# A change to a kernel

A Trainium2 kernel in raw Bass. Each change is traced through the code before it is run; then its result is given, and at the end why.

## The inputs

From the reference program:

~~~python
kernel_name = 'mk_sandwich_d1_jaxref_r8_7156fe'
_drawn_inputs = setup_inputs
def setup_inputs(seed: int=0):
    np.random.seed(seed)
    _w = jnp.asarray
    def _L0_attn_setup():
        import jax, jax.numpy as jnp
        import numpy as np
        N_EMBD = 128
        N_HEAD = 16
        HEAD_SIZE = 64
        LN_EPS = 0.001
        key = jax.random.key(seed)
        ks = jax.random.split(key, 7)
        B, S, D, H, E = (4, 256, N_EMBD, N_HEAD, HEAD_SIZE)
        x = jax.random.normal(ks[0], (B, S, D), dtype=jnp.float32)
        scale = 1.0 / np.sqrt(D)
        Wq = jax.random.normal(ks[1], (H, D, E), dtype=jnp.float32) * scale
        Wk = jax.random.normal(ks[2], (H, D, E), dtype=jnp.float32) * scale
        Wv = jax.random.normal(ks[3], (H, D, E), dtype=jnp.float32) * scale
        Wo = jax.random.normal(ks[4], (H * E, D), dtype=jnp.float32) * scale
        gamma = jnp.ones((D,), dtype=jnp.float32)
        beta = jnp.zeros((D,), dtype=jnp.float32)
        return {'x': x, 'Wq': Wq, 'Wk': Wk, 'Wv': Wv, 'Wo': Wo, 'gamma': gamma, 'beta': beta}
    _L0_attn_in = _L0_attn_setup()
    def _L0_ffn_setup():
        import jax, jax.numpy as jnp
        import numpy as np
        S, B, H, F, E, K = (256, 4, 128, 512, 8, 2)
        key = jax.random.key(seed)
        k1, k2, k3, k4 = jax.random.split(key, 4)
        scale_h = 1.0 / np.sqrt(H)
        scale_f = 1.0 / np.sqrt(F)
        return {'x': jax.random.normal(k1, (S, B, H), dtype=jnp.float32), 'router_w': jax.random.normal(k2, (H, E), dtype=jnp.float32) * scale_h, 'w1': jax.random.normal(k3, (E, H, F), dtype=jnp.float32) * scale_h, 'w2': jax.random.normal(k4, (E, F, H), dtype=jnp.float32) * scale_f}
    _L0_ffn_in = _L0_ffn_setup()
    _d = {'L0_attn_x': _L0_attn_in['x'], 'L0_attn_Wq': _L0_attn_in['Wq'], 'L0_attn_Wk': _L0_attn_in['Wk'], 'L0_attn_Wv': _L0_attn_in['Wv'], 'L0_attn_Wo': _L0_attn_in['Wo'], 'L0_attn_gamma': _L0_attn_in['gamma'], 'L0_attn_beta': _L0_attn_in['beta'], 'L0_ffn_router_w': _L0_ffn_in['router_w'], 'L0_ffn_w1': _L0_ffn_in['w1'], 'L0_ffn_w2': _L0_ffn_in['w2']}
    _x0 = _d['L0_attn_x']
    _d['L0_attn_x'] = jax.random.normal(jax.random.fold_in(jax.random.key(seed), 1), (16, 256, 128), dtype=_x0.dtype)
    del _x0
    return _d
def setup_inputs(seed=0):
    import zlib
    import numpy as np
    out = dict(_drawn_inputs(seed))
    spreads = {'L0_attn_gamma': (1.0, 0.2), 'L0_attn_beta': (0.0, 0.1)}
    factors = {}
    for name, (base, spread) in spreads.items():
        noise = np.random.default_rng([zlib.crc32(name.encode()), seed]).standard_normal(out[name].shape)
        drawn = base * np.exp(spread * noise) if base else spread * noise
        out[name] = jnp.asarray(drawn.astype(out[name].dtype))
    for name, factor in factors.items():
        out[name] = (out[name] * factor).astype(out[name].dtype)
    return out
~~~

## The kernel

This version passes the check below. Parts that the changes do not touch are left out, as marked.

~~~python
from contextlib import ExitStack
import concourse.bass as bass
from concourse import mybir
ALU = mybir.AluOpType
ACT = mybir.ActivationFunctionType
F32 = mybir.dt.float32
F32R = mybir.dt.float32r
BF16 = mybir.dt.bfloat16
U32 = mybir.dt.uint32
I32 = mybir.dt.int32
AX_X = mybir.AxisListType.X
P = 128
LN_EPS = 1e-5
ATT_EPS = 1e-3
MASKED = -3.0e38
def sandwich_kernel(nc, x, wq, wk, wv, wo, gamma, beta, router_w, w1, w2, out):
    B, S, D = x.shape
    H, _, E = wq.shape
    NE, _, F = w1.shape
    T = S // P
    NP = H // 2
    NF = F // P
    NT = B * T
    GT = 4
    NG = NT // GT
    N = NT * P
    K = 2
    CAP = N + P
    TILES = K * NT + NE
    RING = 8
    REC = D + 4
    C_ID, C_GATE = D, D + 1
    SPARE = NE + TILES - K * NT
    assert (D, E, T, NP, F) == (P, P // 2, 2, 8, 512) and NT % GT == 0 and TILES % RING == 0
    x_tiles = x.rearrange("b (t p) d -> b p t d", p=P)
    sent = nc.dram_tensor("sent_rows", ((NE + 1) * CAP, REC), F32, kind="Internal").ap()
    back = nc.dram_tensor("expert_rows", (K * N + SPARE * P, D), F32, kind="Internal").ap()
    back_groups = back[0:K * N, :].rearrange("(r g k p) d -> r g p k d", r=K, k=GT, p=P)
    out_groups = out.rearrange("b (t p) d -> p (b t) d", p=P).rearrange("p (g k) d -> g p k d", k=GT)
    with ExitStack() as ctx:
        def sb(name, shape, dt=F32):
            return ctx.enter_context(nc.sbuf_tensor(name, shape, dt))
        def bank(name):
            return ctx.enter_context(nc.psum_tensor(name, [P, 512], F32))
        sems = {}
        def sem(name):
            if name not in sems:
                sems[name] = ctx.enter_context(nc.semaphore(name))
            return sems[name]
        wqk_in = sb("wqk_in", [P, 2, H, E])
        wq_in, wk_in = wqk_in[:, 0], wqk_in[:, 1]
        wqT = sb("wqT", [P, NP, P])
        wkT = sb("wkT", [P, NP, P])
        m_f = wqk_in[:].rearrange("p a h e -> p (a h e)").rearrange("p (h d) -> p h d", h=H)
        m_hi = sb("m_hi", [P, H, P], F32R)
# ... lines 56 to 58 left out
        wv_lo = sb("wv_lo", [P, H * E], F32R)
        wo_sb = sb("wo_sb", [P, NP, D])
        w1_in = sb("w1_in", [P, NE, F])
        w1_hi = sb("w1_hi", [P, NE, F], F32R)
# ... lines 63 to 69 left out
        mask = sb("mask", [P, P], BF16)
        half = sb("half", [P, GT])
        ln_eps = sb("ln_eps", [P, GT])
        att_eps = sb("att_eps", [P, GT])
        x_in = sb("x_in", [P, T, D])
        x_res = sb("x_res", [P, T, D])
        xn = sb("xn", [P, T, D])
        xn_res = sb("xn_res", [P, T, D])
        xt_st = sb("xt_st", [P, S])
        xt = sb("xt", [P, S])
        xt_hi = sb("xt_hi", [P, S], F32R)
        xt_lo = sb("xt_lo", [P, S], F32R)
        yq = sb("yq", [P, 2, S])
        v_sb = sb("v_sb", [P, T, H * E])
        prob = sb("prob", [P, 2, 2, 3 * P])
        nmax = sb("nmax", [P, 2, 4])
        den = sb("den", [P, 2, 4])
        rden = sb("rden", [P, 2, 4])
        pT0 = sb("pT0", [P, 2, S])
        pT1 = sb("pT1", [P, 2, P])
        hT = sb("hT", [P, S])
        x1 = sb("x1", [P, NT, D])
        att = sb("att", [P, T, D])
# ... lines 93 to 113 left out
        before = sb("before", [P, 2 * T * NE])
# ... lines 115 to 122 left out
        earlier = sb("earlier", [P, P], BF16)
# ... lines 124 to 147 left out
        S1 = [bank("S1a"), bank("S1b")]
        S0, PT0, PT1, O, M, A = (bank(n) for n in ("S0", "PT0", "PT1", "O", "M", "A"))
        y_mm, y_sb = sem("y_mm"), sem("y_sb")
        s1_mm, s0_mm = sem("s1_mm"), sem("s0_mm")
        mx1, mx0, ex1, ex0 = sem("mx1"), sem("mx0"), sem("ex1"), sem("ex0")
        rc, nrm = sem("rc"), sem("nrm")
        t0_mm, t1_mm = sem("t0_mm"), sem("t1_mm")
        pt0_sb, pt1_sb = sem("pt0_sb"), sem("pt1_sb")
        pv_mm, o_sb = sem("pv_mm"), sem("o_sb")
        got_ld = [sem(f"got_ld{k}") for k in range(RING)]
        back_st = [sem(f"back_st{k}") for k in range(RING)]
        zz_ld = [sem(f"zz_ld{k}") for k in range(4)]
        out_st = [sem(f"out_st{k}") for k in range(2)]
        v_mm, v_done = sem("v_mm"), sem("v_done")
        block = ctx.enter_context(nc.Block())
        LAG = 2
        def over_batches(body):
            def run(eng):
                for b in range(LAG + 1):
                    body(b)
                with eng.Fori(LAG + 1, B - 1) as b:
                    body(b)
                for b in range(B - 1, B + LAG):
                    body(b)
            return run
        def there(b, back=0):
            return not isinstance(b, int) or 0 <= b - back < B
        def at(b, n, size):
            return slice(b * n, b * n + size) if isinstance(b, int) else bass.ds(b * n, size)
# ... lines 177 to 196 left out
            def batch(b):
                if there(b, -1) and there(b):
                    sp.wait_ge(sem("xn_done"), b + 1)
                    sp.dma_start(x_in[:], x_tiles[b + 1]).then_inc(sem("x_in_ld"), 16)
                if there(b, 1):
                    if there(b, 2):
                        sp.wait_ge(sem("x1_done"), b - 1)
                    sp.dma_start(x_res[:], x_tiles[b - 1]).then_inc(sem("x_res_ld"), 16)
            over_batches(batch)(sp)
            def table_values(row, largest, why):
                return nc.values_load_multi_w_load_instructions(
                    row, engines=[mybir.EngineType.SP], min_val=0, max_val=largest,
                    skip_runtime_bounds_check_because=why)[1]
# ... lines 210 to 217 left out
            def load_tiles(it, first):
                rows = table_values(row_of[0:1, at(it, RING, RING)], NE * CAP + (SPARE - NE) * P,
                                    "a tile's rows are in its expert's region or the spare tiles after the last")
                for k in range(RING):
                    if not first:
                        sp.wait_ge(back_st[k], 16 * it)
                    sp.dma_start(got[:, k, :], sent[bass.ds(rows[k], P), :]).then_inc(got_ld[k], 16)
# ... lines 225 to 229 left out
            def load_results(g):
                for r in range(K):
                    sp.dma_start(zz[:, g % 4, r], back_groups[r, g]).then_inc(zz_ld[g % 4], 16)
# ... lines 233 to 242 left out
        def _(pe):
# ... lines 244 to 252 left out
            for h in range(H):
                r = E * (h % 2)
                last = mm((PT1, O, M, A)[h % 2 * 2 + h // 8][:, (h // 2 % 4) * P:(h // 2 % 4 + 1) * P],
                          wqT[r:r + E, h // 2, :], wkT[r:r + E, h // 2, :], start=True, stop=True)
            last.then_inc(sem("m_mm"), 1)
            def product3(dst, a_hi, a_lo, b_hi, b_lo, start=True):
                mm(dst, a_hi, b_hi, start=start, stop=False, skip_group_check=True)
                mm(dst, a_hi, b_lo, start=False, stop=False, skip_group_check=True)
                return mm(dst, a_lo, b_hi, start=False, stop=True, skip_group_check=True)
            def x_transpose(b):
                pe.wait_ge(sem("xn_done"), b + 1)
                for t in range(T):
                    last = nc.tensor.transpose(M[:, t * P:(t + 1) * P], xn[:, t, :], ident[:])
                last.then_inc(sem("xt_mm"), 1)
            def y_proj(c):
                for k in range(2):
                    h = 2 * c + k
                    last = product3(M[:, k * S:(k + 1) * S], m_hi[:, h, :], m_lo[:, h, :],
                                    xt_hi[:], xt_lo[:], start=(k == 0))
                last.then_inc(y_mm, 1)
            def v_proj(t, half_of_heads):
                cols = slice(half_of_heads * 512, half_of_heads * 512 + 512)
                ts = slice(t * P, (t + 1) * P)
                product3(M[:, :], xt_hi[:, ts], xt_lo[:, ts], wv_hi[:, cols], wv_lo[:, cols]).then_inc(v_mm, 1)
            def scores(c):
                bk = S1[c % 2]
                for k in range(2):
                    mm(bk[:, k * S:(k + 1) * S], yq[:, k, P:S], xt[:], start=(k == 0), stop=False,
                       skip_group_check=True)
                for k in range(2):
                    last = mm(bk[:, k * S + P:(k + 1) * S], ident_bf[:], mask[:], start=False, stop=True,
                              skip_group_check=True)
                last.then_inc(s1_mm, 1)
            def scores0():
                for k in range(2):
                    mm(S0[:, k * P:(k + 1) * P], yq[:, k, 0:P], xt[:, 0:P], start=(k == 0), stop=False,
                       skip_group_check=True)
                for k in range(2):
                    last = mm(S0[:, k * P:(k + 1) * P], ident_bf[:], mask[:], start=False, stop=True,
                              skip_group_check=True)
                last.then_inc(s0_mm, 1)
            def pv(c):
                for t, src, cols in ((0, pT0, slice(0, S)), (1, pT1, slice(P, S))):
                    for k in range(2):
                        h = 2 * c + k
                        last = mm(O[k * E:(k + 1) * E, cols], v_sb[:, t, h * E:(h + 1) * E], src[:, k, :],
                                  start=(t == 0), stop=(t == 1), skip_group_check=True)
                last.then_inc(pv_mm, 1)
            def w_o(c):
                for t in range(T):
                    last = mm(A[:, t * D:(t + 1) * D], hT[:, t * P:(t + 1) * P], wo_sb[:, c, :],
                              start=(c == 0 and t == 0), stop=(c == NP - 1), skip_group_check=True)
                if c == NP - 1:
                    last.then_inc(sem("wo_mm"), 1)
            def p_transpose(par):
                for k in range(2):
                    nc.tensor.transpose(PT0[:, k * S:k * S + P], prob[:, par, k, 0:P], ident[:])
                    last = nc.tensor.transpose(PT0[:, k * S + P:(k + 1) * S], prob[:, par, k, P:2 * P], ident[:])
                last.then_inc(t0_mm, 1)
                for k in range(2):
                    last = nc.tensor.transpose(PT1[:, k * P:(k + 1) * P], prob[:, par, k, 2 * P:3 * P], ident[:])
                last.then_inc(t1_mm, 1)
            pe.wait_ge(sem("m_ok"), 1)
            x_transpose(0)
            pe.wait_ge(sem("xt_split"), 1)
            pe.wait_ge(sem("m_split"), 1)
            y_proj(0)
            pe.wait_ge(sem("wv_ok"), 1)
            pe.wait_ge(y_sb, 1)
            v_proj(0, 0)
            pe.wait_ge(v_done, 1)
            v_proj(1, 0)
            pe.wait_ge(sem("xt_ok"), 1)
            pe.wait_ge(sem("mask_ok"), 1)
            scores(0)
            scores0()
            pe.wait_ge(v_done, 2)
            y_proj(1)
            pe.wait_ge(sem("wo_ld"), 16)
            def batch(b):
                for j in range(NP):
                    p = NP * b + j
                    first = isinstance(b, int) and b == 0
                    nxt = there(b) if j < NP - 1 else there(b, -1)
                    nxt2 = there(b) if j < NP - 2 else there(b, -1)
                    last1 = there(b, 1) if j < 1 else there(b)
                    last2 = there(b, 1) if j < 2 else there(b)
                    if nxt and there(b):
                        pe.wait_ge(y_sb, p + 2)
                        if j == NP - 1:
                            pe.wait_ge(sem("xt_ok"), b + 2)
                        if not (first and j == 0):
                            pe.wait_ge(ex1, p)
                        scores((j + 1) % 2)
                        pe.wait_ge(ex0, p + 1)
                        scores0()
                    if nxt2 and there(b):
                        if j in (0, 1, 2, 7) and not (first and j == 0):
                            pe.wait_ge(v_done, 4 * b + (5 if j == 7 else j + 2))
                        if j == 5 and there(b, -1):
                            pe.wait_ge(sem("xt_st"), b + 2)
                        if j == 6:
                            pe.wait_ge(sem("xt_split"), b + 2)
                        if there(b, 2):
                            if j == 3:
                                pe.wait_ge(sem("xfT_sb"), b - 1)
                            if j == 4:
                                pe.wait_ge(sem("lg_done"), b - 1)
                        y_proj((j + 2) % NP)
                    if last2:
                        pe.wait_ge(o_sb, p - 1)
                        if j == 2 and not first:
                            pe.wait_ge(sem("att_done"), b)
                        w_o((j - 2) % NP)
                    if last1:
                        pe.wait_ge(pt0_sb, p)
# ... lines 369 to 371 left out
                        if j == 1:
                            pe.wait_ge(v_done, 4 * b + 2)
                        if j == 5:
                            pe.wait_ge(v_done, 4 * b + 4)
                        pv((j - 1) % NP)
                    extra = there(b) and (j in (0, 1) or (j in (4, 6, 7) and there(b, -1)))
                    router = there(b, 2) and j in (2, 3)
                    if (extra or router) and nxt2 and there(b):
                        pe.wait_ge(y_sb, p + 3)
                    if extra:
                        if j in (0, 1):
                            v_proj(j, 1)
                        elif j == 4:
                            x_transpose(b + 1)
                        else:
                            v_proj(j - 6, 0)
                    if router and j == 2:
                        pe.wait_ge(sem("xf_done"), b - 1)
                        for t in range(T):
                            last = nc.tensor.transpose(M[:, t * P:(t + 1) * P], xf[:, t, :], ident[:])
                        last.then_inc(sem("xfT_mm"), 1)
                    if router and j == 3:
                        pe.wait_ge(sem("xfT_sb"), b - 1)
                        for t in range(T):
                            last = mm(M[:, t * NE:(t + 1) * NE], xfT[:, t * P:(t + 1) * P], rw_sb[:],
                                      start=(t == 0), stop=True, skip_group_check=True)
                        last.then_inc(sem("logit_mm"), 1)
                    if there(b):
# ... lines 400 to 403 left out
                    if there(b, 2) and j == 6:
                        if not there(b):
                            pe.wait_ge(pt1_sb, NP * B)
                            pe.wait_ge(sem("before_sb"), b - 2)
                        rows_before(b - 2)
                    if there(b):
                        p_transpose(j % 2)
            def rows_before(r):
                pe.wait_ge(sem("sel_ok"), r + 1)
                c = 2 * P
                groups = [(0, [(earlier, 0)]), (1, [(earlier, 1), (ones_bf, 0)]), (2, [(ones_bf, 0), (ones_bf, 1)])]
                for g, terms in groups:
                    for n, (lhs, t) in enumerate(terms):
                        last = mm(PT1[:, c + g * NE:c + (g + 1) * NE], lhs[:], sel_bf[:, t, :],
                                  start=(g == 0), stop=(n == len(terms) - 1), skip_group_check=True)
                last.then_inc(sem("before_mm"), 1)
# ... lines 420 to 428 left out
            def experts(it):
                return nc.values_load_multi_w_load_instructions(
                    expert_of[0:1, at(it, RING, RING + 2)], engines=[mybir.EngineType.PE], min_val=0,
                    max_val=(NE - 1) * F,
                    skip_runtime_bounds_check_because="the table's entries are clamped to the last expert")[1]
            def rows_T(n, k, it, first):
                pe.wait_ge(got_ld[k], 16 * (it + 1))
                if not first:
                    pe.wait_ge(sem("g_split"), n)
                nc.tensor.transpose(PT1[:, 0:P], got[:, k, 0:D], ident[:]).then_inc(sem("gT_mm"), 1)
            def up(n, k, e, first):
                pe.wait_ge(sem("g_split"), n + 1)
                if not first:
                    pe.wait_ge(sem("gelu"), n - 1)
                c = bass.ds(e, F)
                product3(up_bank[k % 2][:, :], gT_hi[:, k % 2, :], gT_lo[:, k % 2, :], w1h[:, c], w1l[:, c])\
                    .then_inc(sem("up_mm"), 1)
            def hidden_T(n, k, first):
                pe.wait_ge(sem("gelu"), n + 1)
                if not first:
                    pe.wait_ge(sem("hidT_sb"), n)
                for c in range(NF):
                    last = nc.tensor.transpose(PT0[:, c * P:(c + 1) * P], hid[:, k % 2, c * P:(c + 1) * P], ident[:])
                last.then_inc(sem("hidT_mm"), 1)
            def down(n, k, e, first):
                pe.wait_ge(sem("hidT_sb"), n + 1)
                if not first:
                    pe.wait_ge(sem("yo_done"), n - 1)
                w2_e = w2f[:, bass.ds(e, F)]
                for c in range(NF):
                    last = mm(out_bank[k % 2][:, 0:D], hidT[:, k % 2, c * P:(c + 1) * P], w2_e[:, c * D:(c + 1) * D], start=(c == 0), stop=(c == NF - 1))
                last.then_inc(sem("out_mm"), 1)
# ... lines 461 to 481 left out
        def _(dve):
            v = nc.vector
            def stats(kind, src, tiles, done):
                for t in range(tiles):
                    last = v.bn_stats(stat[kind][:, t, :], src[:, t, :])
                return last
            def moments(kind, tiles):
                for t in range(tiles):
                    last = v.bn_aggr(mv[kind][:, t, :], stat[kind][:, t, :])
                return last
            def normalise(kind, dst, src, tiles):
                for t in range(tiles):
                    last = v.tensor_scalar(dst[:, t, :], src[:, t, :], mv[kind][:, t, 0:1], rstd[kind][:, t:t + 1],
                                           ALU.subtract, ALU.mult)
                return last
            def layer_stats(kind, src, tiles, n):
                stats(kind, src, tiles, n)
                dve.drain()
                moments(kind, tiles).then_inc(sem(f"mv_{kind}"), 1)
            dve.wait_ge(sem("x_in_ld"), 16)
            layer_stats("x", x_in, T, 1)
            dve.wait_ge(sem("wT_mm"), 2)
            v.tensor_copy(wkT[:, 0:4, :], S0[:].rearrange("p (c d) -> p c d", c=4))
            v.tensor_copy(wkT[:, 4:8, :], PT0[:].rearrange("p (c d) -> p c d", c=4)).then_inc(sem("wT_sb"), 1)
            dve.wait_ge(sem("rstd_x"), 1)
            normalise("x", xn, x_in, T).then_inc(sem("xn_done"), 1)
            dve.wait_ge(sem("m_mm"), 1)
            for n, bk in enumerate((PT1, O, M, A)):
                last = v.tensor_scalar(m_f[:, 8 * (n % 2) + n // 2:8 * (n % 2) + 8:2, :], bk[:].rearrange("p (c d) -> p c d", c=4),
                                       float(E) ** -0.5, None, ALU.mult)
            last.then_inc(sem("m_ok"), 1)
            dve.wait_ge(sem("m_ok"), 1)
            v.tensor_copy(m_hi[:], m_f).then_inc(sem("w_hi"), 1)
            dve.wait_ge(sem("w_hi"), 1)
            v.tensor_tensor(m_lo[:], m_f, m_hi[:].bitcast(F32), ALU.subtract).then_inc(sem("m_split"), 1)
            dve.wait_ge(sem("wv_ld"), 16)
            v.tensor_copy(wv_hi[:], wv_in[:]).then_inc(sem("w_hi"), 1)
            dve.wait_ge(sem("w_hi"), 2)
            v.tensor_tensor(wv_lo[:], wv_in[:], wv_hi[:].bitcast(F32), ALU.subtract).then_inc(sem("wv_ok"), 1)
            def x_split(b):
                dve.wait_ge(sem("xt_st"), b + 1)
                v.tensor_copy(xt_hi[:], xt_st[:]).then_inc(sem("xt_h"), 1)
                dve.wait_ge(sem("xt_h"), b + 1)
                v.tensor_tensor(xt_lo[:], xt_st[:], xt_hi[:].bitcast(F32), ALU.subtract).then_inc(sem("xt_split"), 1)
            def maxima(p, par):
                dve.wait_ge(s1_mm, p + 1)
                v.tensor_reduce(nmax[:, par, 0:2], S1[par][:].rearrange("p (k t) -> p k t", k=2), AX_X, ALU.max,
                                negate=True).then_inc(mx1, 1)
                dve.wait_ge(s0_mm, p + 1)
                v.tensor_reduce(nmax[:, par, 2:4], S0[:, 0:2 * P].rearrange("p (k t) -> p k t", k=2), AX_X, ALU.max,
                                negate=True).then_inc(mx0, 1)
            x_split(0)
            dve.wait_ge(sem("xt_split"), 1)
            v.tensor_copy(xt[:], xt_st[:]).then_inc(sem("xt_ok"), 1)
            maxima(0, 0)
            def batch(b):
                for j in range(NP):
                    p = NP * b + j
                    par = j % 2
                    if there(b):
                        dve.wait_ge(ex0, p + 1)
                        v.reciprocal(rden[:, par, :], den[:, par, :]).then_inc(rc, 1)
                        dve.wait_ge(rc, p + 1)
                        for k in range(2):
                            v.tensor_scalar(prob[:, par, k, P:3 * P], prob[:, par, k, P:3 * P],
                                            rden[:, par, k:k + 1], None, ALU.mult)
                            q = v.tensor_scalar(prob[:, par, k, 0:P], prob[:, par, k, 0:P],
                                                rden[:, par, 2 + k:3 + k], None, ALU.mult)
                        q.then_inc(nrm, 1)
                        if j < NP - 1 or there(b, -1):
                            maxima(p + 1, (j + 1) % 2)
                    if there(b, 1):
                        tail(b - 1, j)
                    if there(b) and there(b, -1):
                        ahead(b + 1, j)
                    if there(b, 2):
                        router(b - 2, j)
                    if there(b, 2) and j == NP - 1:
                        dispatch(b - 2)
                    if there(b, 2) and j == 6:
                        if there(b):
                            dve.wait_ge(t1_mm, p + 1)
                        dve.wait_ge(sem("before_mm"), b - 1)
                        v.tensor_copy(before[:, 0:(T + 1) * NE], PT1[:, 2 * P:2 * P + (T + 1) * NE])\
                            .then_inc(sem("before_sb"), 1)
                    if there(b):
                        dve.wait_ge(t1_mm, p + 1)
                        v.tensor_copy(pT1[:], PT1[:, 0:2 * P].rearrange("p (k s) -> p k s", k=2)).then_inc(pt1_sb, 1)
            def over_e(a):
                return a.unsqueeze(2).broadcast_to([P, T, NE])
            def router(r, j):
                if j == 0:
                    rows = x1[:, at(r, T, T), :]
                    dve.wait_ge(sem("x1_done"), r + 1)
                    for t in range(T):
                        v.bn_stats(stat["f"][:, t, :], rows[:, t, :])
                    dve.drain()
                    moments("f", T).then_inc(sem("mv_f"), 1)
                if j == 1:
                    rows = x1[:, at(r, T, T), :]
                    dve.wait_ge(sem("rstd_f"), r + 1)
                    if not (isinstance(r, int) and r == 0):
                        dve.wait_ge(sem("rec_ok"), r)
                    for t in range(T):
                        q = v.tensor_scalar(xf[:, t, :], rows[:, t, :], mv["f"][:, t, 0:1],
                                            rstd["f"][:, t:t + 1], ALU.subtract, ALU.mult)
                    q.then_inc(sem("xf_done"), 1)
                if j == 3:
                    logits = M[:, 0:T * NE].rearrange("p (t e) -> p t e", t=T)
                    dve.wait_ge(sem("logit_mm"), r + 1)
                    v.tensor_reduce(rmax[:], logits, AX_X, ALU.max)
                    dve.drain()
                    v.tensor_tensor(lg[:], logits, over_e(rmax[:]), ALU.subtract).then_inc(sem("lg_done"), 1)
                if j == 4:
                    dve.wait_ge(sem("rexp"), r + 1)
                    v.tensor_reduce(rsum[:], ex[:], AX_X, ALU.add)
                    dve.drain()
                    v.reciprocal(rrs[:], rsum[:])
                    dve.drain()
                    v.tensor_tensor(pr[:], ex[:], over_e(rrs[:]), ALU.mult)
                    dve.drain()
                    for t in range(T):
                        v.max(top[:, t, :], pr[:, t, :])
                    dve.drain()
                    for t in range(T):
                        v.max_index(topi[:, t, :], top[:, t, :], pr[:, t, :])
                    if not (isinstance(r, int) and r == 0):
                        dve.wait_ge(sem("sent_st"), 16 * K * T * r)
                    for k in range(K):
                        v.tensor_copy(rec[k][:, :, C_GATE], top[:, :, k])
                        v.tensor_copy(rec[k][:, :, C_ID].bitcast(I32), ids[:, k, :])
                if j == 5:
                    dve.drain()
                    v.tensor_copy(topf[:], topi[:])
                    v.tensor_scalar(ids[:], ids[:], float(S), None, ALU.add)
                    dve.drain()
                    for k in range(K):
                        v.tensor_tensor(sel[k][:], iota_e[:], over_e(topf[:, :, k]), ALU.is_equal)
                    dve.drain()
                    v.tensor_tensor(sel_bf[:], sel[0][:], sel[1][:], ALU.add).then_inc(sem("sel_ok"), 1)
            def dispatch(r):
                dve.drain()
                v.tensor_tensor(place[:], before[:, 0:T * NE].rearrange("p (t e) -> p t e", t=T),
                                base[:].unsqueeze(1).broadcast_to([P, T, NE]), ALU.add)
                dve.drain()
                v.tensor_tensor(base[:], base[:], before[:, T * NE:(T + 1) * NE], ALU.add)
                for k in range(K):
                    v.tensor_tensor(picked[:, k], place[:], sel[k][:], ALU.mult)
                dve.drain()
                v.tensor_reduce(slot_f[:], picked[:], AX_X, ALU.add)
                dve.drain()
                v.tensor_copy(slot[:], slot_f[:]).then_inc(sem("slot_ok"), 1)
            def ahead(b, j):
                if j == 0:
                    dve.wait_ge(sem("x_in_ld"), 16 * b + 16)
                    layer_stats("x", x_in, T, b + 1)
                if j == 3:
                    dve.wait_ge(sem("rstd_x"), b + 1)
                    dve.wait_ge(sem("xn_kept"), b)
                    normalise("x", xn, x_in, T).then_inc(sem("xn_done"), 1)
                if j == 5:
                    dve.wait_ge(y_mm, NP * b)
                    x_split(b)
                if j == 6:
                    v.tensor_copy(xt[:], xt_st[:]).then_inc(sem("xt_ok"), 1)
            def tail(b, j):
                if j == 1:
                    dve.wait_ge(sem("wo_mm"), b + 1)
                    v.tensor_tensor(att[:], xn_res[:], A[:, 0:T * D].rearrange("p (t d) -> p t d", t=T), ALU.add)\
                        .then_inc(sem("att_done"), 1)
                    dve.wait_ge(sem("att_done"), b + 1)
                    layer_stats("a", att, T, b + 1)
                if j == 2:
                    dve.wait_ge(sem("rstd_a"), b + 1)
                    normalise("a", z1, att, T).then_inc(sem("z1_done"), 1)
                if j == 4:
                    dve.wait_ge(sem("z2_done"), b + 1)
                    layer_stats("z", z2, T, b + 1)
                if j == 6:
                    dve.wait_ge(sem("rstd_z"), b + 1)
                    normalise("z", z3, z2, T).then_inc(sem("z3_done"), 1)
# ... lines 663 to 665 left out
            def over_tiles(a):
                return a.unsqueeze(1).broadcast_to([1, TILES, NE])
            dve.drain()
            v.tensor_copy(pad_row[:], base[0:1, :]).then_inc(sem("pads_known"), 1)
            v.tensor_tensor(cnt_f[:], base[0:1, :], base0[0:1, :], ALU.subtract)
            dve.drain()
            v.tensor_scalar(cnt_i[:], cnt_f[:], float(P - 1), None, ALU.add)
# ... lines 673 to 698 left out
            def split_rows(n, k):
                dve.wait_ge(sem("gT_mm"), n + 1)
                v.tensor_copy(gT_hi[:, k % 2, :], PT1[:, 0:P]).then_inc(sem("g_h"), 1)
                dve.wait_ge(sem("g_h"), n + 1)
                v.tensor_tensor(gT_lo[:, k % 2, :], PT1[:, 0:P], gT_hi[:, k % 2, :].bitcast(F32), ALU.subtract)\
                    .then_inc(sem("g_split"), 1)
            split_rows(0, 0)
            split_rows(1, 1)
            def ring(n0, last):
                for k in range(RING):
                    dve.wait_ge(sem("hidT_mm"), n0 + k + 1)
                    if not (isinstance(n0, int) and n0 == 0 and k < 2):
                        dve.wait_ge(sem("out_mm"), n0 + k - 1)
                    v.tensor_copy(hidT[:, k % 2, :], PT0[:]).then_inc(sem("hidT_sb"), 1)
                    if not (last and k >= RING - 2):
                        if isinstance(n0, int) and n0 == 0 and k == 0:
                            dve.wait_ge(sem("up_mm"), 1)
                        split_rows(n0 + k + 2, k)
# ... lines 717 to 720 left out
            for g in range(NG + 1):
# ... lines 722 to 735 left out
                if g >= 1:
# ... lines 737 to 740 left out
                    for t in range(GT):
                        q = v.tensor_scalar(z[:, 0, t, :], z[:, 0, t, :], mv[o][:, t, 0:1], rstd[o][:, t:t + 1],
                                            ALU.subtract, ALU.mult)
                    q.then_inc(sem("zn_done"), 1)
        @block.scalar
        def _(act):
            a = nc.scalar
            act.wait_ge(sem("wT_mm"), 1)
            a.activation(wqT[:, 0:4, :], S1[0][:].rearrange("p (c d) -> p c d", c=4), ACT.Copy)
            a.activation(wqT[:, 4:8, :], S1[1][:].rearrange("p (c d) -> p c d", c=4), ACT.Copy)\
                .then_inc(sem("wT_sb"), 1)
            def xt_copy(b):
                act.wait_ge(sem("xt_mm"), b + 1)
                a.activation(xt_st[:], M[:, 0:S], ACT.Copy).then_inc(sem("xt_st"), 1)
            def y_copy(p):
                act.wait_ge(y_mm, p + 1)
                a.activation(yq[:], M[:].rearrange("p (k s) -> p k s", k=2), ACT.Copy).then_inc(y_sb, 1)
            def exps(p, par):
                act.wait_ge(mx1, p + 1)
                for k in range(2):
                    q = a.activation(prob[:, par, k, P:3 * P], S1[par][:, k * S:(k + 1) * S], ACT.Exp,
                                     bias=nmax[:, par, k:k + 1], accum_out=den[:, par, k:k + 1])
                q.then_inc(ex1, 1)
                act.wait_ge(mx0, p + 1)
                for k in range(2):
                    q = a.activation(prob[:, par, k, 0:P], S0[:, k * P:(k + 1) * P], ACT.Exp,
                                     bias=nmax[:, par, 2 + k:3 + k], accum_out=den[:, par, 2 + k:3 + k])
                q.then_inc(ex0, 1)
            def v_copy(n, t, half_of_heads):
                act.wait_ge(v_mm, n)
                a.activation(v_sb[:, t, half_of_heads * 512:half_of_heads * 512 + 512], M[:], ACT.Copy)\
                    .then_inc(v_done, 1)
            def o_copy(p):
                act.wait_ge(pv_mm, p + 1)
                a.activation(hT[:], O[:, 0:S], ACT.Copy).then_inc(o_sb, 1)
            xt_copy(0)
            y_copy(0)
            v_copy(1, 0, 0)
            v_copy(2, 1, 0)
            act.wait_ge(s0_mm, 1)
            y_copy(1)
            exps(0, 0)
            def batch(b):
                for j in range(NP):
                    p = NP * b + j
                    first = isinstance(b, int) and b == 0
                    if there(b):
                        if j < NP - 2 or there(b, -1):
                            y_copy(p + 2)
                        if j < NP - 1 or there(b, -1):
                            if not (first and j == 0):
                                act.wait_ge(t1_mm, p)
                            exps(p + 1, (j + 1) % 2)
                    if (there(b) and not (first and j == 0)) or (j == 0 and there(b, 1)):
                        o_copy(p - 1)
                    if there(b):
                        if there(b, -1) and j == 4:
                            act.wait_ge(sem("xt_ok"), b + 1)
                            xt_copy(b + 1)
                        if j in (0, 1):
                            v_copy(4 * b + 3 + j, j, 1)
                        if there(b, -1) and j in (6, 7):
                            v_copy(4 * b + j - 1, j - 6, 0)
                    if there(b, 2):
                        if j == 2:
                            act.wait_ge(sem("xfT_mm"), b - 1)
                            a.activation(xfT[:], M[:, 0:S], ACT.Copy).then_inc(sem("xfT_sb"), 1)
                        if j == 3:
                            act.wait_ge(sem("lg_done"), b - 1)
                            a.activation(ex[:], lg[:], ACT.Exp).then_inc(sem("rexp"), 1)
                        if j == 5:
                            if there(b, 3):
                                act.wait_ge(sem("sent_st"), 16 * K * T * (b - 2))
                            for k in range(K):
                                q = a.activation(rec[k][:, :, 0:D], xf[:], ACT.Copy)
                            q.then_inc(sem("rec_ok"), 1)
                    if there(b):
                        act.wait_ge(t0_mm, p + 1)
                        a.activation(pT0[:], PT0[:].rearrange("p (k s) -> p k s", k=2), ACT.Copy)\
                            .then_inc(pt0_sb, 1)
            over_batches(batch)(act)
            def gelu(n, k, first):
                act.wait_ge(sem("up_mm"), n + 1)
                if not first:
                    act.wait_ge(sem("hidT_mm"), n - 1)
                a.activation(hid[:, k % 2, :], S1[k % 2][:], ACT.Gelu_apprx_tanh).then_inc(sem("gelu"), 1)
            def gated(n, k, first, it, step):
                act.wait_ge(sem("out_mm"), n + 1)
                if not first:
                    act.wait_ge(back_st[k], 16 * (it if step > 0 else it - 1))
                a.activation(yo[:, k, :], (O, M)[k % 2][:, 0:D], ACT.Copy, scale=got[:, k, C_GATE:C_GATE + 1])\
                    .then_inc(sem("yo_done"), 1)
            def ring(it, first, last):
                for k in range(RING):
                    n = it * RING + k
                    if not (last and k == RING - 1):
                        gelu(n + 1, (k + 1) % RING, first and k == 0)
                    if not (first and k == 0):
                        gated(n - 1, (k - 1) % RING, first or (isinstance(it, int) and it == 1 and k == 0), it, k)
                if last:
                    gated(n, k, False, it, k + 1)
# ... lines 842 to 848 left out
        def _(pool):
# ... lines 850 to 874 left out
            q.iota(tile_no[:], pattern=[[1, TILES]], base=0, channel_multiplier=0,
                   allow_small_or_imprecise_dtypes=True).then_inc(sem("iota_ok"), 1)
            pool.wait_ge(sem("iota_ok"), 1)
            q.affine_select(out=earlier[:], in_=earlier[:], compare_op=ALU.is_gt, fill=0.0, base=0,
# ... lines 879 to 881 left out
            def inverse_root(kind, tiles, eps, n):
                pool.wait_ge(sem(f"mv_{kind}"), n)
                q.tensor_tensor(ve[kind][:, 0:tiles], mv[kind][:, 0:tiles, 1], eps[:, 0:tiles], ALU.add)\
                    .then_inc(sem(f"ve_{kind}"), 1)
                pool.wait_ge(sem(f"ve_{kind}"), n)
                q.tensor_tensor(rstd[kind][:, 0:tiles], ve[kind][:, 0:tiles], half[:, 0:tiles], ALU.pow)\
                    .then_inc(sem(f"rstd_{kind}"), 1)
# ... lines 889 to 894 left out
            pool.wait_ge(sem("w1_h"), 1)
            q.tensor_tensor(w1_lo[:], w1_in[:], w1_hi[:].bitcast(F32), ALU.subtract).then_inc(sem("w1_ok"), 1)
            def tail(b):
                inverse_root("a", T, att_eps, b + 1)
                if not (isinstance(b, int) and b == B - 1):
                    q.tensor_copy(xn_res[:], xn[:]).then_inc(sem("xn_kept"), 1)
                pool.wait_ge(sem("z1_done"), b + 1)
                q.tensor_tensor(z2[:], z1[:], gamma_t[:], ALU.mult).then_inc(sem("z_g"), 1)
                pool.wait_ge(sem("z_g"), b + 1)
                q.tensor_tensor(z2[:], z2[:], beta_t[:], ALU.add).then_inc(sem("z2_done"), 1)
            def tail_end(b):
                inverse_root("z", T, ln_eps, b + 1)
                pool.wait_ge(sem("z3_done"), b + 1)
                pool.wait_ge(sem("x_res_ld"), 16 * b + 16)
                q.tensor_tensor(x1[:, at(b, T, T), :], x_res[:], z3[:], ALU.add).then_inc(sem("x1_done"), 1)
            def send(r):
                pool.wait_ge(sem("slot_ok"), r + 1)
                pool.wait_ge(sem("rec_ok"), r + 1)
                q.sem_inc(sem("send_turn"), 1)
                for k in range(K):
                    for t in range(T):
                        q.indirect_dma_start(sent, bass.IndirectOffsetOnAxis(ap=slot[:, k, t:t + 1], axis=0),
                                             rec[k][:, t, :], None).then_inc(sem("sent_st"), 16)
            def batch(b):
                if there(b) and there(b, -1):
                    inverse_root("x", T, ln_eps, b + 2)
                if there(b, 2):
                    inverse_root("f", T, ln_eps, b - 1)
                if there(b, 1):
                    tail(b - 1)
                    tail_end(b - 1)
                if isinstance(b, int) and b == B + 1:
                    send(b - 3)
                if there(b, 2) and not (isinstance(b, int) and b == B):
                    send(b - 2)
            over_batches(batch)(pool)
            def store(n, k):
                pool.wait_ge(sem("yo_done"), n + 1)
                q.sem_inc(sem("store_turn"), 1)
                q.indirect_dma_start(back, bass.IndirectOffsetOnAxis(ap=got[:, k, C_ID:C_ID + 1].bitcast(I32), axis=0),
                                     yo[:, k, :], None).then_inc(back_st[k], 16)
# ... lines 936 to 952 left out
_INS = ["L0_attn_x", "L0_attn_Wq", "L0_attn_Wk", "L0_attn_Wv", "L0_attn_Wo", "L0_attn_gamma", "L0_attn_beta",
        "L0_ffn_router_w", "L0_ffn_w1", "L0_ffn_w2"]
def kernel(**inputs):
# ... lines 956 to 960 left out
    for name in _INS:
        a = np.ascontiguousarray(inputs[name])
        arrays[name] = a
        args.append(nc.dram_tensor(name, a.shape, mybir.dt.from_np(a.dtype), kind="ExternalInput").ap())
    out = nc.dram_tensor("out", arrays["L0_attn_x"].shape, F32, kind="ExternalOutput").ap()
# ... lines 966 to 969 left out
~~~

## The check

Each version is built for the chip and then run in the instruction-level simulator with its race detector on. The run must end, and the outputs must be finite and agree with the reference within bounds. A version can fail by a data race, a semaphore race, a deadlock, NaN or inf, wrong values, a read of memory that it has not written, or a refusal by the build. The simulator fills memory that was never written with NaN and refuses most reads of bytes that still belong to an earlier tile.

## Change 1, to the kernel above

~~~diff
--- before.py
+++ after.py
@@ -76,10 +76,14 @@
         xn = sb("xn", [P, T, D])
         xn_res = sb("xn_res", [P, T, D])
         xt_st = sb("xt_st", [P, S])
-        xt = sb("xt", [P, S])
+        xt = sb("xt", [P, P])
+        xs_hi = sb("xs_hi", [P, S], F32R)
+        xs_lo = sb("xs_lo", [P, S], F32R)
         xt_hi = sb("xt_hi", [P, S], F32R)
         xt_lo = sb("xt_lo", [P, S], F32R)
-        yq = sb("yq", [P, 2, S])
+        yq = sb("yq", [P, 2, P])
+        yq_hi = sb("yq_hi", [P, 2, P], F32R)
+        yq_lo = sb("yq_lo", [P, 2, P], F32R)
         v_sb = sb("v_sb", [P, T, H * E])
         prob = sb("prob", [P, 2, 2, 3 * P])
         nmax = sb("nmax", [P, 2, 4])
@@ -159,6 +163,7 @@
         zz_ld = [sem(f"zz_ld{k}") for k in range(4)]
         out_st = [sem(f"out_st{k}") for k in range(2)]
         v_mm, v_done = sem("v_mm"), sem("v_done")
+        y_h, y_lo = sem("y_h"), sem("y_lo")
         block = ctx.enter_context(nc.Block())
         LAG = 2
         def over_batches(body):
@@ -277,15 +282,15 @@
             def scores(c):
                 bk = S1[c % 2]
                 for k in range(2):
-                    mm(bk[:, k * S:(k + 1) * S], yq[:, k, P:S], xt[:], start=(k == 0), stop=False,
-                       skip_group_check=True)
+                    product3(bk[:, k * S:(k + 1) * S], yq_hi[:, k, :], yq_lo[:, k, :], xs_hi[:], xs_lo[:],
+                             start=(k == 0))
                 for k in range(2):
                     last = mm(bk[:, k * S + P:(k + 1) * S], ident_bf[:], mask[:], start=False, stop=True,
                               skip_group_check=True)
                 last.then_inc(s1_mm, 1)
             def scores0():
                 for k in range(2):
-                    mm(S0[:, k * P:(k + 1) * P], yq[:, k, 0:P], xt[:, 0:P], start=(k == 0), stop=False,
+                    mm(S0[:, k * P:(k + 1) * P], yq[:, k, :], xt[:], start=(k == 0), stop=False,
                        skip_group_check=True)
                 for k in range(2):
                     last = mm(S0[:, k * P:(k + 1) * P], ident_bf[:], mask[:], start=False, stop=True,
@@ -319,11 +324,14 @@
             y_proj(0)
             pe.wait_ge(sem("wv_ok"), 1)
             pe.wait_ge(y_sb, 1)
+            pe.wait_ge(y_lo, 1)
             v_proj(0, 0)
             pe.wait_ge(v_done, 1)
             v_proj(1, 0)
             pe.wait_ge(sem("xt_ok"), 1)
             pe.wait_ge(sem("mask_ok"), 1)
+            pe.wait_ge(y_lo, 1)
+            pe.wait_ge(sem("xs_ok"), 1)
             scores(0)
             scores0()
             pe.wait_ge(v_done, 2)
@@ -339,14 +347,17 @@
                     last2 = there(b, 1) if j < 2 else there(b)
                     if nxt and there(b):
                         pe.wait_ge(y_sb, p + 2)
+                        pe.wait_ge(y_lo, p + 2)
                         if j == NP - 1:
                             pe.wait_ge(sem("xt_ok"), b + 2)
+                            pe.wait_ge(sem("xs_ok"), b + 2)
                         if not (first and j == 0):
                             pe.wait_ge(ex1, p)
                         scores((j + 1) % 2)
                         pe.wait_ge(ex0, p + 1)
                         scores0()
                     if nxt2 and there(b):
+                        pe.wait_ge(y_lo, p + 2)
                         if j in (0, 1, 2, 7) and not (first and j == 0):
                             pe.wait_ge(v_done, 4 * b + (5 if j == 7 else j + 2))
                         if j == 5 and there(b, -1):
@@ -378,6 +389,7 @@
                     router = there(b, 2) and j in (2, 3)
                     if (extra or router) and nxt2 and there(b):
                         pe.wait_ge(y_sb, p + 3)
+                        pe.wait_ge(y_lo, p + 3)
                     if extra:
                         if j in (0, 1):
                             v_proj(j, 1)
@@ -518,11 +530,18 @@
             v.tensor_copy(wv_hi[:], wv_in[:]).then_inc(sem("w_hi"), 1)
             dve.wait_ge(sem("w_hi"), 2)
             v.tensor_tensor(wv_lo[:], wv_in[:], wv_hi[:].bitcast(F32), ALU.subtract).then_inc(sem("wv_ok"), 1)
+            def xs_copy():
+                v.tensor_copy(xt[:], xt_st[:, 0:P])
+                v.tensor_copy(xs_lo[:], xt_lo[:].bitcast(F32)).then_inc(sem("xt_ok"), 1)
             def x_split(b):
                 dve.wait_ge(sem("xt_st"), b + 1)
                 v.tensor_copy(xt_hi[:], xt_st[:]).then_inc(sem("xt_h"), 1)
                 dve.wait_ge(sem("xt_h"), b + 1)
                 v.tensor_tensor(xt_lo[:], xt_st[:], xt_hi[:].bitcast(F32), ALU.subtract).then_inc(sem("xt_split"), 1)
+            def y_low(p):
+                dve.wait_ge(y_h, p + 1)
+                v.tensor_tensor(yq_lo[:], M[:].rearrange("p (k s) -> p k s", k=2)[:, :, P:S], yq_hi[:].bitcast(F32),
+                                ALU.subtract).then_inc(y_lo, 1)
             def maxima(p, par):
                 dve.wait_ge(s1_mm, p + 1)
                 v.tensor_reduce(nmax[:, par, 0:2], S1[par][:].rearrange("p (k t) -> p k t", k=2), AX_X, ALU.max,
@@ -532,8 +551,10 @@
                                 negate=True).then_inc(mx0, 1)
             x_split(0)
             dve.wait_ge(sem("xt_split"), 1)
-            v.tensor_copy(xt[:], xt_st[:]).then_inc(sem("xt_ok"), 1)
+            xs_copy()
+            y_low(0)
             maxima(0, 0)
+            y_low(1)
             def batch(b):
                 for j in range(NP):
                     p = NP * b + j
@@ -550,6 +571,8 @@
                         q.then_inc(nrm, 1)
                         if j < NP - 1 or there(b, -1):
                             maxima(p + 1, (j + 1) % 2)
+                        if j < NP - 2 or there(b, -1):
+                            y_low(p + 2)
                     if there(b, 1):
                         tail(b - 1, j)
                     if there(b) and there(b, -1):
@@ -643,7 +666,7 @@
                     dve.wait_ge(y_mm, NP * b)
                     x_split(b)
                 if j == 6:
-                    v.tensor_copy(xt[:], xt_st[:]).then_inc(sem("xt_ok"), 1)
+                    xs_copy()
             def tail(b, j):
                 if j == 1:
                     dve.wait_ge(sem("wo_mm"), b + 1)
@@ -753,8 +776,13 @@
                 act.wait_ge(sem("xt_mm"), b + 1)
                 a.activation(xt_st[:], M[:, 0:S], ACT.Copy).then_inc(sem("xt_st"), 1)
             def y_copy(p):
+                y = M[:].rearrange("p (k s) -> p k s", k=2)
                 act.wait_ge(y_mm, p + 1)
-                a.activation(yq[:], M[:].rearrange("p (k s) -> p k s", k=2), ACT.Copy).then_inc(y_sb, 1)
+                a.activation(yq_hi[:], y[:, :, P:S], ACT.Copy).then_inc(y_h, 1)
+                a.activation(yq[:], y[:, :, 0:P], ACT.Copy).then_inc(y_sb, 1)
+            def xs_copy(b):
+                act.wait_ge(sem("xt_split"), b + 1)
+                a.activation(xs_hi[:], xt_hi[:].bitcast(F32), ACT.Copy).then_inc(sem("xs_ok"), 1)
             def exps(p, par):
                 act.wait_ge(mx1, p + 1)
                 for k in range(2):
@@ -774,6 +802,7 @@
                 act.wait_ge(pv_mm, p + 1)
                 a.activation(hT[:], O[:, 0:S], ACT.Copy).then_inc(o_sb, 1)
             xt_copy(0)
+            xs_copy(0)
             y_copy(0)
             v_copy(1, 0, 0)
             v_copy(2, 1, 0)
@@ -791,6 +820,8 @@
                             if not (first and j == 0):
                                 act.wait_ge(t1_mm, p)
                             exps(p + 1, (j + 1) % 2)
+                        if j == 6 and there(b, -1):
+                            xs_copy(b + 1)
                     if (there(b) and not (first and j == 0)) or (j == 0 and there(b, 1)):
                         o_copy(p - 1)
                     if there(b):
~~~

### Trace

1. Inventory, in diff order.
 - Buffers: `xt` shrinks to [P,P] and `yq` to [P,2,P]. `xs_hi`, `xs_lo`, `yq_hi` and `yq_lo` are new, all F32R.
 - Semaphores: `y_h`, `y_lo` and `xs_ok` are new.
 - PE: `scores` uses `product3` on the F32R pairs; `scores0` uses whole `yq` and `xt`. `y_lo` and `xs_ok` waits are added in the prologue and in `batch`.
 - DVE: `xs_copy` writes `xt` and `xs_lo`. `y_low` reads bank M and `yq_hi` and writes `yq_lo`; it is called in the prologue and after `maxima`.
 - ACT: `y_copy` becomes two activations from M. A new `xs_copy` writes `xs_hi`.

2. Space. The growth is 2048 (`xs_*`) + 2048 (`yq_hi`, `yq_lo`) - 512 - 1024 = 2560 bytes per partition. The total cannot be formed, because many allocations are left out.

3. Operand legality. In `product3(bk[:, k*S:(k+1)*S], yq_hi[:, k, :], yq_lo[:, k, :], xs_hi[:], xs_lo[:])` the stationary is 128x128, the moving is 128x256 and the output is 256 fp32 columns. For k=0 and k=1 that fills exactly one 2 KiB bank. `y_low` takes one PSUM input [P,2,128] and one SBUF input of the same shape, within the one-PSUM-input limit of the Trainium skill's PSUM page.

4. Accumulation in S1. Does `stop=True` inside `product3`, ahead of the mask matmul, break the sum? For k=0 the start clears the bank's bits. For k=1, `start=False` meets clear bits, so its first product overwrites and the next two add. The mask then adds on columns whose bits are set. The PSUM page says `last_mm` has no observable effect, and `skip_group_check=True` is on each. The values hold.

5. Prologue liveness.
 - ACT: `xt_copy(0)`, then `xs_copy(0)` waiting `xt_split` 1, then `y_copy(0)` waiting `y_mm` 1.
 - DVE: `x_split(0)` needs `xt_st` 1, given earlier by ACT. Then come `xs_copy()`, `y_low(0)` on `y_h` 1, `maxima(0)` and `y_low(1)` on `y_h` 2.
 - PE: `y_proj(0)`, `y_lo` 1, two `v_proj`, `xt_ok` 1, `xs_ok` 1, `scores(0)`, `scores0()`, `v_done` 2, `y_proj(1)`.
 - `maxima(0)` needs only scores 0, and `y_low(1)` needs `y_proj(1)`, which needs no later DVE work. No cycle appears.

6. Loop liveness, b=0 j=0, p=0. PE waits `y_lo` 2, supplied by `y_low(1)`, and issues `scores(1)`. It waits `y_lo` 2 again and issues `y_proj(2)`. The extra `v_proj(0,1)` waits `y_lo` 3. DVE reaches `y_low(2)` after `maxima(1)`, which needs `s1_mm` 2 and `s0_mm` 2; both were issued already.
 Middle trip, b=5 j=4, p=44: `y_proj(6)` waits `lg_done` 4, given by DVE at j=3; `y_low(46)` follows, then the PE extra proceeds on `y_lo` 47.
 At j=6, `y_proj(0)` of the next batch needs `xt_split` b+2, issued by DVE at j=5, ahead of `y_low(p+2)`.
 Last batch, b=15: `y_low` runs for j=0..5, ending at p+2=127, and `nxt2` ends at the same j. The counts match.

7. `yq_hi`, `yq` and `yq_lo` are single buffers. Could `y_copy(p+2)` overwrite what `scores(p+1)` reads? It waits `y_mm` p+3, which follows `scores(p+1)` on PE, where matmuls complete in program order. Nor can a later `y_copy` overwrite `yq_hi` under `y_low`, since PE waits `y_lo` before the next `y_proj`.

8. Overwriting of `xs_*` and `xt`. At j=6 the ACT `xs_copy(b+1)` follows `exps(p+1)`, whose `mx1` follows `s1_mm` for pair 7 of batch b, the last reader of `xs_hi`. The DVE copy follows `maxima(p+1)`, so `xs_lo` and `xt` are free too. `scores` of the next batch waits `xt_ok` b+2 and `xs_ok` b+2.

9. Does DVE read `xt_lo` stale at j=6? The prologue has `dve.wait_ge(sem("xt_split"), 1)`; `ahead` has none. However, `y_low(p+2)` at j=6 waits `y_h` from ACT, which waited `y_mm` for the next batch's `y_proj(0)`, which waited `xt_split` b+2. That chain starts at completion of the `xt_lo` write and ends on DVE before `xs_copy()`, so the read is ordered even for b=0, where the router's drain is absent.

10. PE overwriting M: `v_proj`, `x_transpose` and the router's writes wait both `y_sb` and `y_lo` p+3, and `y_proj` waits `y_lo` p+2. PE is therefore kept away from both readers.

11. The two readers of M against each other. ACT does
 `a.activation(yq_hi[:], y[:, :, P:S], ACT.Copy).then_inc(y_h, 1)` and then
 `a.activation(yq[:], y[:, :, 0:P], ACT.Copy).then_inc(y_sb, 1)`.
 DVE does `dve.wait_ge(y_h, p + 1)` and reads M columns P:S of each k. Is DVE held until the second activation ends? `y_h` fires on the first, and `y_low` never waits `y_sb`. Nor does the ACT second copy wait `y_lo`.
 At p=0, DVE may already sit at its wait when `y_h` reaches 1. It then starts on M while ACT streams its other 256 elements per partition from M, about 0.2 µs or more by the ScalarE page's rate. Both cover 128 partitions of one bank.
 The columns are disjoint, but the PSUM page says ScalarE-read with VectorE-read on one bank and quadrant raises `PSUM_COLLISION`, disjoint columns included, and that readers mostly get wrong data. The old kernel had one ACT read of M here, so this pair is new.

12. Does another line separate them? Between `y_h` and `y_low` DVE has only that wait. In the steady state DVE may reach it late, after `maxima`, but nothing forces that. In the prologue DVE has only two short copies after `x_split(0)`, while `y_h` awaits a whole `y_proj(0)`, so simultaneous access is likely there.

13. Weighing. Liveness, buffer reuse and arithmetic close. What remains is the unordered ACT and DVE reading of bank M at each `y_copy`/`y_low` pair. Both sides are reads, so the forecast depends on the checker treating that bank conflict as the hardware does. The likely first failure is a PSUM bank conflict on M.

Verdict before the run: it fails with a data race (chance of passing: 40 in 100).

### Result

The version failed with a data race.

~~~text
PsumBankConflict: PSUM bank conflict (core 0): DVE READ(M) and the earlier Activation READ(M) both use PSUM bank 6, partitions 0-31, and nothing orders them: the earlier instruction is Activation instruction #6 and engine DVE is only synchronized with Activation instructions through #5.
Prior Instruction I-5102 : ACT Activation out=[dt.float32@yq_set:[[256, 128], [1, 256]]] in=[dt.float32@M_set:[[512, 128], [256, 2], [1, 128]], 0, 1, 0] func=ActivationFunctionType.Copy  update:S[y_sb]++1
Current Instruction I-3637 : DVE TensorTensor wait:S[y_h]>=1 out=[dt.float32r@yq_lo_set:[[256, 128], [1, 256]]] in=[dt.float32@M_set+128:[[512, 128], [256, 2], [1, 128]], dt.float32@yq_hi_set:[[256, 128], [1, 256]]] op=AluOpType.subtract  update:S[y_lo]++1
~~~

## Trying a fix

Step 11 found this fault: the message's Activation instruction #6 is the `yq` copy that raises `y_sb`, while `y_low` waits only `y_h` from #5 and reads `M`, PSUM bank 6. A repair can order `y_low` after #6; the existing `y_sb` count does so for every pair.

~~~diff
--- before.py
+++ after.py
@@ -541,4 +541,5 @@
             def y_low(p):
                 dve.wait_ge(y_h, p + 1)
+                dve.wait_ge(y_sb, p + 1)
                 v.tensor_tensor(yq_lo[:], M[:].rearrange("p (k s) -> p k s", k=2)[:, :, P:S], yq_hi[:].bitcast(F32),
                                 ALU.subtract).then_inc(y_lo, 1)
~~~

Each `y_copy(p)` raises `y_sb` once, so the count p + 1 holds DVE until both ACT reads of `M` end. ACT waits on nothing between its two copies, so no cycle is added. Later ACT reads of `M` follow PE writes that wait for `y_lo`, which separates the other direction. The remaining risk is a fault hidden behind this one, in the `xs_lo` and `xt` reuse or in left-out lines; the printed orders for those close. Chance of passing: 86 in 100.

The patched version passed the check.

The run confirms, in the simulator and not on a chip, that `dve.wait_ge(y_sb, p + 1)` orders `y_low` after both ACT reads of `M`, and that no second fault was hidden behind the first. The printed orders bear on the `xs_lo` and `xt` reuse only; for the left-out lines the passing run is the only evidence. The patch cures the fault. It gives up the overlap of `y_low` with the `yq` copy. The wait on `y_h` stays but is now implied by the later one, and the high and low split remains whole.

## Why change 1 failed

The rule comes from the Trainium skill's PSUM page: accesses by two engines to one bank and quadrant must be ordered, reads included and disjoint columns included.

Before the change, `y_copy` read `M` in one activation, and DVE did not read `M` for these pairs at all, so `y_sb` on that activation was enough to hold PE back. A chip run of the failing version would be exposed too; actual overlap there was not run.

The trace in hindsight. The forecast was right. Step 11 decided it by naming the pair exactly, and step 12 placed it at the prologue, where the failing run stopped. Step 10 is worded too broadly: for b = 16 and 17, `there(b)` is false and the router's writes to `M` skip the waits on `y_sb` and `y_lo`. Its conclusion stands, because PE already waited for both counts to reach 128 at b = 15, j = 6.

Recounted, these hold: 2560 bytes of growth in step 2, `y_lo` 47 from `y_low(46)` in step 6, and 256 elements at 0.833 ns, about 213 ns, in step 11.

The first result settles the doubt left in step 13: the checker counts two reads as a bank conflict. It left steps 5 to 10 open, since the run stopped at the first conflict. The patched version passed with those lines in place, so the liveness and reuse they argue for held in its run. Its build also settles the space total that step 2 left open.

To carry over. When two of TensorE, ScalarE and VectorE access one PSUM bank and quadrant, check that every access by one engine to that bank and quadrant is ordered with every access by the other, even for reads of disjoint columns; a semaphore on the first of two activations does not cover the second.
